# A change to a kernel

A Trainium2 kernel in raw Bass for eight cores. Each change is traced through the code before it is run; then its result is given, and at the end why.

## The inputs

From the reference program:

~~~python
kernel_name = 'mk_adj_resnorm_d2_adj_256_128d64'
~~~

The reference program's inputs, by name, type and shape, before any split over the cores:

~~~text
x: float32 [8, 2048, 256]
adj: int32 [2048, 2048]
L0_gnn_Wq: float32 [256, 256]
L0_gnn_bq: float32 [256]
L0_gnn_Wk: float32 [256, 256]
L0_gnn_bk: float32 [256]
L0_gnn_Wv: float32 [256, 256]
L0_gnn_bv: float32 [256]
L0_gnn_Wo: float32 [256, 256]
L0_gnn_bo: float32 [256]
L0_gnn_gamma: float32 [256]
L0_gnn_beta: float32 [256]
L1_gnn_W: float32 [256, 256]
L1_gnn_a: float32 [4, 128]
~~~

## The kernel

This version passes the check below. Parts that the changes do not touch are left out, as marked.

~~~python
from contextlib import ExitStack
import concourse.bass as bass
from concourse import mybir
ALU = mybir.AluOpType
ACT = mybir.ActivationFunctionType
AX = mybir.AxisListType
F32 = mybir.dt.float32
F16 = mybir.dt.float16
BF16 = mybir.dt.bfloat16
I32 = mybir.dt.int32
CORES = 8
P = 128
N, F = 2048, 256
H, D = 4, 64
CHUNK = 256
NC = N // CHUNK
NT = N // P
GROUP = 512
NG = N // GROUP
GT = GROUP // P
FT = F // P
DV = D + 1
DX = 2 * DV
HALF = N // 2
HT = HALF // P
CLIP = 80.0
EPS = 1e-5
SHIFT0 = 5.84
SHIFT1 = 8.3177661667
STEP = float(2 ** 30)
UNITS = NG * NC * H
PER_G = NC * H
STEPS = NG * NC
CTX_LAG, DEN_LAG, ADD_LAG = 4, 4, 5
PROBS, LOWS = 5, 4
LOW_EVERY = 8
SLOTS = 3
PIECES = 2 * H
PT = NT // 2
DMA = 16
def unit(k):
    return k // PER_G, k % PER_G // H, k % H
def adds_until(k):
    g, c, h = unit(k)
    return g * (PER_G - H) + ((c - 1) * H + h + 1 if c else 0)
def low_by_vector(k):
    return k % LOW_EVERY == LOW_EVERY - 1 or k == UNITS - 1
def lows(k):
    by_vector = sum(low_by_vector(i) for i in range(k + 1))
    return by_vector, k + 1 - by_vector
def piece(p, jt):
    if p < EARLY and jt < PT:
        return p
    h = PASSES[p][0]
    return W_PIECES.index((h, jt // PT, h))
def wide(p, jt):
    if p < H:
        return jt % 2 == 0 or p < EARLY and jt < PT
    return p >= LAST - 1 or jt % 2 == 0 or jt in (5, 11)
def narrow_before(m):
    return sum(not wide(p, jt) for p, jt in SEQ[:m])
def side_jobs():
    jobs = [(("V", 0, 0), 0, 1), (("V", 0, 1), 1, 1)]
# ... lines 64 to 67 left out
    for g in range(1, NG):
# ... lines 69 to 79 left out
        jobs += [(job, PER_G * g + u, n) for job, u, n in sorted(at, key=lambda a: a[1])]
    return jobs
FIRST_JOBS = [("Q", 0, 0), ("K", 0, 0), ("Q", 0, 1), ("K", 0, 1)]
SIDE_JOBS = side_jobs()
DRAIN_JOBS = [("T2", NG - 2, 0), ("T2", NG - 2, 1)]
NORM_JOBS = [("T1", NG - 1, 0), ("T1", NG - 1, 1), ("Wo", NG - 1, 0), ("Wo", NG - 1, 1)]
FILL_JOBS = [("AB", NG - 2, 0), ("Wh", NG - 2, 0), ("Wh", NG - 2, 1), ("AT", NG - 2, 0)]
LAST_JOBS = [("T2", NG - 1, 0), ("T2", NG - 1, 1), ("AB", NG - 1, 0), ("max", 0, 0), ("max", 1, 0),
             ("Wh", NG - 1, 0), ("Wh", NG - 1, 1), ("AT", NG - 1, 0)]
ORDER = FIRST_JOBS + [job for job, _, _ in SIDE_JOBS] + DRAIN_JOBS + NORM_JOBS + FILL_JOBS + LAST_JOBS
JOB = {job: i for i, job in enumerate(ORDER)}
PIECE_AT = {u + i: (job, i, n) for job, u, n in SIDE_JOBS for i in range(n)}
ENDED_AT = {u + n - 1: job for job, u, n in SIDE_JOBS}
SIDE = 6
PASSES = ([(0, 0, HT), (1, 0, HT), (0, HT, HT), (1, HT, HT), (2, 0, HT), (3, 0, HT), (2, HT, HT)] +
          [(H - 1, t, GT) for t in range(HT, NT, GT)])
LAST = len(PASSES) - 1
LOADS = LAST
EARLY = 2
SEQ = ([(p, jt) for p in range(EARLY) for jt in range(PT)] + [(p, jt) for p in range(EARLY) for jt in range(PT, NT)] +
       [(p, jt) for p in range(EARLY, len(PASSES)) for jt in range(NT)])
M_AT = {tile: m for m, tile in enumerate(SEQ)}
SCALE_AT = {M_AT[p, NT - 1] + 4: p for p in range(LAST)}
W_PIECES = [(0, 0, 2), (1, 0, 3), (0, 1, 0), (1, 1, 1), (0, 0, 0), (1, 0, 1), (2, 0, 2), (2, 1, 2), (3, 0, 3), (3, 1, 3)]
BY_VECTOR = (2, 3)
W_HIGH_AT = {19 + 8 * i: 4 + i for i in range(len(W_PIECES) - 4)}
ELU_AT = {(4, 5): 0, (4, 9): 1, (4, 13): 2, (5, 6): 3, (5, 12): 4, (6, 6): 5, (7, 9): 6, (8, 9): 7}
PROJECTED = ("Q", "K", "V")
PROJECTIONS = [job for job in ORDER if job[0] in PROJECTED]
QK = [job for job in PROJECTIONS if job[0] != "V"]
TURNS = [job for job in ORDER if job[0] in ("T1", "T2")]
def build(nc, xT, x, adjT, WqT, WkT, WvT, WoT, bq, bk, bv, bo, gamma, beta, W1, a1, out):
    with ExitStack() as ctx:
        def sb(name, shape, dt):
            return ctx.enter_context(nc.sbuf_tensor(name, shape, dt))
        def sem(name):
            return ctx.enter_context(nc.semaphore(name))
        edge = sb("edge", [P, NT, N], BF16)
        clip_hi = sb("clip_hi", [P, 2, 2, GROUP], BF16)
        adj_in = sb("adj_in", [P, 2, 2, GROUP], I32)
        xt_wh = sb("xt_wh", [P, NT * H * DV], F32)
        xk = sb("xk", [P, 2, GT, F], F32)
        w_t = sb("w_t", [P, 4, FT, F], F32)
# ... lines 123 to 158 left out
        gat_rden = sb("gat_rden", [P, HT], F32)
        sizes = {"q16": 4096, "k16": 4096, "v_hi": NC * H * DV, "v_lo": NC * H * D, "probs": PROBS * 1024, "low": LOWS * 512,
                 "parts": 1024, "ctx": 2048}
        sizes1 = {"w_hi": H * NT * DX // 2, "w_lo": H * NT * DX // 2, "steps": 2 * HALF, "g": 2 * HALF, "n": 2 * HALF,
                  "ctx1": NT * F, "prod_b": PT * DX}
        room = sb("room", [P, max(sum(sizes.values()), sum(sizes1.values()))], F32)
        place = {}
        for layer in (sizes, sizes1):
            at = 0
            for name, size in layer.items():
                place[name] = room[:, at:at + size]
                at += size
        q16 = place["q16"].bitcast(F16).rearrange("p (s k h n) -> p s k h n", s=2, k=2, h=H)
        k16 = place["k16"].bitcast(F16).rearrange("p (c h n) -> p c h n", c=NC, h=H)
        v_hi = place["v_hi"].bitcast(BF16).rearrange("p (c h t d) -> p c h t d", c=NC, h=H, t=2)
        v_lo = place["v_lo"].bitcast(F16).rearrange("p (c h t d) -> p c h t d", c=NC, h=H, t=2)
        probs = place["probs"].rearrange("p (u j n) -> p u j n", u=PROBS, j=2)
        probs_hi = place["probs"].bitcast(BF16).rearrange("p (u j n w) -> p u j n w", u=PROBS, j=2, w=2)[:, :, :, :, 1]
        probs_lo = place["low"].bitcast(F16).rearrange("p (u j n) -> p u j n", u=LOWS, j=2)
        parts = place["parts"].bitcast(F16).rearrange("p (s k n) -> p s k n", s=2, k=2)
        ctx0 = place["ctx"].rearrange("p (s t f) -> p s t f", s=2, t=GT)
        a_all = ctx0[:, 1, 0:2, :].rearrange("p t f -> p (t f)").rearrange("p (h s d) -> p h s d", h=H, s=2)
        wa_prod = ctx0[:, 1, 2:4, :].rearrange("p t (h d) -> p t h d", h=H)
        bv_all = ctx0[:, 1, 0, :].rearrange("p (f n) -> p f n", f=FT)
        x_t = xt_wh[:, 0:NG * FT * GROUP].rearrange("p (g f n) -> p g f n", g=NG, f=FT)
        turned = w_t[:, 1:3, :, :].rearrange("p w t f -> p (w t f)").rearrange("p (f n) -> p f n", f=FT)
        wh = xt_wh[:, :].rearrange("p (t h d) -> p t h d", t=NT, h=H)
        x1_all = xt_wh[:, 0:NT * F].rearrange("p (t f) -> p t f", f=F)
        w_hi = place["w_hi"].bitcast(BF16).rearrange("p (h t d) -> p h t d", h=H, t=NT)
        w_lo = place["w_lo"].bitcast(F16).rearrange("p (h t d) -> p h t d", h=H, t=NT)
        step_bufs = place["steps"].bitcast(BF16).rearrange("p (u n) -> p u n", u=4)
        g_bufs = place["g"].bitcast(BF16).rearrange("p (u n) -> p u n", u=4)
        n_bufs = place["n"].bitcast(BF16).rearrange("p (u n) -> p u n", u=4)
        ctx1 = place["ctx1"].rearrange("p (t f) -> p t f", f=F)
        prod_b = place["prod_b"]
        prod_a = xk[:, :, :, :].rearrange("p s t f -> p (s t f)")[:, 0:PT * DX]
        prod_0 = xt_wh[:, GT * (NG - 2) * H * DV:GT * (NG - 1) * H * DV].rearrange("p (t d) -> p t d", d=DX)
        prods = [b.rearrange("p (t d) -> p t d", d=DX) for b in (prod_a, prod_b)]
        elu_e = w_t[:, :, :, :].rearrange("p w t f -> p (w t f)").rearrange("p (u t d) -> p u t d", u=4, t=HT)
        gat_s = clip_hi[:, :, :, :].rearrange("p s j n -> p (s j n)").bitcast(F32)[:, 0:HT * DV].rearrange(
            "p (t d) -> p t d", d=DV)
        a_bc = adj_in[:, :, :, :].bitcast(F32).rearrange("p s j n -> p s (j n)")
        ps = ctx.enter_context(nc.psum_tensor("ps", [P, 8, 512], F32))
        a_dram = nc.dram_tensor("a_scratch", (NG, H, GROUP), F32, kind="Internal").ap()
        x1_dram = nc.dram_tensor("x1_scratch", (N, F), F32, kind="Internal").ap()
        s_wq = sem("wq_loaded")
        s_wk = sem("wk_loaded")
        s_b = sem("qkv_biases_loaded")
        s_wv = sem("wv_loaded")
        s_wl = sem("other_weights_loaded")
        s_xt = [sem(f"xt_loaded{g}") for g in range(NG)]
        s_xk = [sem(f"x_loaded{i}") for i in range(2)]
        s_adj = [sem(f"adj_loaded{i}") for i in range(2)]
        s_setup = sem("pool_setup")
        s_const = sem("consts_set")
        s_edge = sem("edge_made")
        s_ch = sem("clip_hi_made")
        s_s0 = sem("scores_filled")
        s_cl = sem("scores_clipped")
        s_e0 = sem("probs_made")
        s_lo_v = sem("probs_low_by_vector")
        s_lo_p = sem("probs_low_by_pool")
        s_o0 = sem("ctx_filled")
        s_rd = sem("rden_made")
        s_sc = sem("ctx_scaled")
        s_add = sem("ctx_added")
        s_fill = sem("side_filled")
        s_rs = sem("resid_made")
        s_hi = sem("projection_high_made")
        s_qkl = sem("qk_low_made")
        s_vl = sem("v_low_made")
        s_kst = [sem(f"k_stacked{p}") for p in range(FT)]
        s_qst = [sem(f"q_stacked{p}") for p in range(FT)]
        s_bv = sem("bv_on_all_columns")
        s_bias = sem("biases_made")
        s_wa = sem("wa_made")
        s_tt = sem("turned_copied")
        s_beta = sem("beta_added")
        s_mv = sem("means_and_variances")
        s_nst = sem("norm_factor_steps")
        s_lnf = sem("first_norm_factors")
        s_ln1 = sem("first_norm_applied")
        s_gam = sem("gamma_applied")
        s_z = sem("residual_added")
        s_ln2 = sem("second_norm_factors")
        s_x1 = sem("x1_made")
        s_x1s = sem("x1_stored")
        s_ab = sem("ab_copied")
        s_ar = sem("a_rows_made")
        s_as = sem("a_rows_stored")
        s_whc = sem("wh_copied")
        s_wh1 = sem("wh_ones_set")
        s_gv = sem("gat_vector")
        s_xy = sem("gat_exps")
        s_ge = sem("early_gat_vector")
# ... lines 254 to 275 left out
        def bank_of(job):
            return SIDE + JOB[job] % 2
        def copies_until(kind, g):
            return TURNS.index((kind, g, 1)) + 1
        def x1_t(g):
            if g == NG - 1:
                return turned
            return xt_wh[:, (2048, 3072, 3120)[g]:][:, 0:FT * GROUP].rearrange("p (f n) -> p f n", f=FT)
        def used(job):
            kind, g, i = job
            if kind in ("Q", "K"):
                return s_qkl, QK.index(job) + 1
            return {"V": (s_vl, 2 * g + i + 1), "bias": (s_bias, 1),
                    "T1": (s_tt, TURNS.index(job) + 1 if job in TURNS else 0),
                    "T2": (s_tt, TURNS.index(job) + 1 if job in TURNS else 0),
                    "Wo": (s_rs, 2 * g + i + 1), "Wh": (s_whc, 2 * g + i + 1),
                    "AB": (s_ab, g + 1), "AT": (s_ar, g + 1), "max": (s_gv, 2 * g + 2),
                    "early max": (s_ge, 2 * g + 2)}[kind]
        def prod(r):
            return prod_0 if r < EARLY else prods[r % 2]
        def piece_tiles(r):
            h, kh, place_h = W_PIECES[r]
            return slice(PT * kh, PT * kh + PT), h, place_h
        block = ctx.enter_context(nc.Block())
        @block.sync
        def _(sp):
            def load_adj(s):
                g, c = divmod(s, NC)
                if s >= 2:
                    sp.wait_ge(s_edge, s - 1)
                src = adjT[c * CHUNK:(c + 1) * CHUNK, g * GROUP:(g + 1) * GROUP].rearrange("(j p) n -> p j n", p=P)
                sp.dma_start(adj_in[:, s % 2, :, :], src).then_inc(s_adj[s % 2], DMA)
            def load_xt(g):
                src = xT[:, g * GROUP:(g + 1) * GROUP].rearrange("(f p) n -> p f n", p=P)
                sp.dma_start(x_t[:, g, :, :], src).then_inc(s_xt[g], DMA)
            def load_x(g):
                if g >= 2:
                    sp.wait_ge(s_x1s, DMA * (g - 1))
                    sp.wait_ge(s_fill, JOB["T2", g - 2, 1] + 1)
                src = x[g * GROUP:(g + 1) * GROUP, :].rearrange("(t p) f -> p t f", p=P)
                sp.dma_start(xk[:, g % 2, :, :], src).then_inc(s_xk[g % 2], DMA)
            def stack_k(tg, p):
                sp.wait_ge(s_qkl, QK.index(("K", tg, p)) + 1)
                for e in range(2):
                    for k in range(2):
                        sp.dma_start(k16[D * k:D * k + D, 2 * tg:2 * tg + 2, 2 * p + e, :],
                                     parts[D * e:D * e + D, 1, k, :].rearrange("p (c n) -> p c n", c=2)
                                     ).then_inc(s_kst[p], DMA)
            def stack_q(g, p):
                sp.wait_ge(s_qkl, QK.index(("Q", g, p)) + 1)
                if g >= 2:
                    sp.wait_ge(s_s0, PER_G * (g - 1))
                for e in range(2):
                    for k in range(2):
                        sp.dma_start(q16[D * k:D * k + D, g % 2, :, 2 * p + e, :],
                                     parts[D * e:D * e + D, 0, :, :]).then_inc(s_qst[p], DMA)
            def store_a(g):
                sp.wait_ge(s_ar, g + 1)
                sp.dma_start(a_dram[g].rearrange("h (t n) -> (h t) n", t=GT), a_rows[:, :]).then_inc(s_as, DMA)
            def store_x1(g):
                sp.wait_ge(s_x1, g + 1)
                dst = x1_dram[g * GROUP:(g + 1) * GROUP, :].rearrange("(t p) f -> p t f", p=P)
                sp.dma_start(dst, xk[:, g % 2, :, :]).then_inc(s_x1s, DMA)
            sp.dma_start(w_t[:, 0, :, :], WqT.rearrange("(t p) f -> p t f", p=P)).then_inc(s_wq, DMA)
# ... lines 340 to 346 left out
            def load_later(s):
                if s in (0, 1):
                    load_xt(2 + s)
                if s == 2:
                    sp.dma_start(w_t[:, 3, :, :], WoT.rearrange("(t p) f -> p t f", p=P)).then_inc(s_wl, DMA)
                    sp.dma_start(w1[:, :, :], W1.rearrange("(t p) f -> p t f", p=P)).then_inc(s_wl, DMA)
                    sp.dma_start(a_all, a1.rearrange("h (s d) -> h s d", s=2).partition_broadcast(P)).then_inc(s_wl, DMA)
                if s == 3:
                    for t, v in ((gamma_all, gamma), (beta_all, beta), (bias_all, bo)):
                        sp.dma_start(t[:, :], v.partition_broadcast(P)).then_inc(s_wl, DMA)
                if s in (4, 6):
                    load_x(s // 2 - 2)
# ... lines 359 to 376 left out
            def load_a(i):
                h, t0, _ = PASSES[i]
                half = t0 // HT
                if i >= 2:
                    sp.wait_ge(s_st, M_AT[i - 2, NT - 1] + 1)
                src = a_dram[2 * half:2 * half + 2, h, :].partition_broadcast(P)
                sp.dma_start(a_bc[:, i % 2, :].rearrange("p (g n) -> p g n", g=2), src).then_inc(s_abc[i % 2], DMA)
            store_x1(NG - 2)
            sp.wait_ge(s_edge, STEPS)
            sp.wait_ge(s_as, DMA * 2)
            for i in range(EARLY):
# ... lines 388 to 408 left out
        def _(pool):
            nc.gpsimd.memset(consts[:, 0:1], SHIFT0).then_inc(s_setup, 1)
            nc.gpsimd.memset(consts[:, 1:2], SHIFT1).then_inc(s_setup, 1)
            nc.gpsimd.memset(consts[:, 2:3], -CLIP).then_inc(s_setup, 1)
            nc.gpsimd.memset(v_hi[:, :, :, :, D:DV].rearrange("p c h t d -> p (c h t) d"), 1.0).then_inc(s_setup, 1)
            nc.gpsimd.memset(ident[:, :], 0.0).then_inc(s_setup, 1)
            nc.gpsimd.memset(ones[:, :], 1.0).then_inc(s_setup, 1)
# ... lines 416 to 419 left out
            def low0(k):
                pool.wait_ge(s_e0, k + 1)
                if k >= LOWS:
                    pool.wait_ge(s_o0, k - LOWS + 1)
                nc.gpsimd.tensor_tensor(probs_lo[:, k % LOWS, :, :], probs[:, k % PROBS, :, :], probs_hi[:, k % PROBS, :, :],
                                        ALU.subtract).then_inc(s_lo_p, 1)
            def add_to_x(g, row, i):
                two = slice(2 * i, 2 * i + 2)
                return nc.gpsimd.tensor_tensor(xk[:, g % 2, two, :], xk[:, g % 2, two, :],
                                               row[:, :].unsqueeze(1).to_broadcast([P, 2, F]), ALU.add)
            def add_beta(g, i):
                pool.wait_ge(s_rs, 2 * g + i + 1)
                add_to_x(g, beta_all, i).then_inc(s_beta, 1)
            def norm_out(g, part, i):
                z = ctx0[:, g % 2, 2 * i:2 * i + 2, :]
                if part == 0:
                    pool.wait_ge(s_ln1, 2 * g + i + 1)
                    nc.gpsimd.tensor_tensor(z, z, gamma_all[:, :].unsqueeze(1).to_broadcast([P, 2, F]),
                                            ALU.mult).then_inc(s_gam, 1)
                else:
                    pool.wait_ge(s_gam, 2 * g + i + 1)
                    pool.wait_ge(s_beta, 2 * g + i + 1)
                    nc.gpsimd.tensor_tensor(z, z, xk[:, g % 2, 2 * i:2 * i + 2, :], ALU.add).then_inc(s_z, 1)
            norms = 0
            def norm_factors(n, ready, at=0):
                nonlocal norms
                norms += 1
                of = slice(at, at + n)
                pool.wait_ge(s_mv, norms)
                nc.gpsimd.tensor_scalar(var[:, of], mv[:, of, 1], EPS, 1.0, ALU.add, ALU.mult).then_inc(s_nst, 1)
                nc.gpsimd.tensor_scalar(neg_mean[:, of], mv[:, of, 0], -1.0, 1.0, ALU.mult, ALU.mult).then_inc(s_nst, 1)
                pool.wait_ge(s_nst, 3 * norms)
                nc.gpsimd.tensor_tensor(rstd[:, of], var[:, of], neg_half[:, of], ALU.pow).then_inc(s_nst, 1)
                pool.wait_ge(s_nst, 3 * norms + 1)
                nc.gpsimd.tensor_tensor(shift[:, of], neg_mean[:, of], rstd[:, of], ALU.mult).then_inc(ready, 1)
            def ones_of_wh(g):
                pool.wait_ge(s_fill, JOB["Wh", g, 0] + 1)
                nc.gpsimd.memset(wh[:, GT * g:GT * g + GT, :, D:DV].rearrange("p t h d -> p (t h) d"),
                                 1.0).then_inc(s_wh1, 1)
# ... lines 459 to 488 left out
            def products_low(r):
                tiles, _, place_h = piece_tiles(r)
                pool.wait_ge(s_wh, r + 1)
                nc.gpsimd.tensor_tensor(w_lo[:, place_h, tiles, :], prod(r), w_hi[:, place_h, tiles, :],
                                        ALU.subtract).then_inc(s_wlo, 1)
            pool.wait_ge(s_xy0, 2)
            nc.gpsimd.tensor_scalar(gat_y0[:, :, :], gat_y0[:, :, :], -1.0, 0.0, ALU.mult, ALU.add).then_inc(s_y0, 1)
# ... lines 496 to 519 left out
            def fill(job):
                if JOB[job] >= 2:
                    pe.wait_ge(*used(ORDER[JOB[job] - 2]))
                return ps[:, bank_of(job), :]
# ... lines 524 to 539 left out
            def bias(job):
                o = fill(job)
                pe.wait_ge(s_wl, DMA * 6)
                pe.wait_ge(s_bv, 1)
                for f in range(FT):
                    last = nc.tensor.matmul(o[:, 0:F], bv_all[:, f, :], w_t[:, 3, f, :],
                                            start=(f == 0), stop=(f == FT - 1))
                last.then_inc(s_fill, 1)
            def turn(job):
                kind, g, f = job
                o = fill(job)
                if f == 0 and kind == "T1":
                    pe.wait_ge(s_const, 1)
                    pe.wait_ge(s_add, adds_until(PER_G * (g + 1) - 1))
                elif f == 0:
                    pe.wait_ge(s_x1, g + 1)
                src = (ctx0 if kind == "T1" else xk)[:, g % 2, :, :]
                for t in range(GT):
                    last = nc.tensor.transpose(o[:, t * P:t * P + P], src[:, t, f * P:f * P + P], ident[:, :])
                last.then_inc(s_fill, 1)
# ... lines 560 to 577 left out
            def node_scores(job, i, n):
                g = job[1]
                o = fill(job) if i == 0 else ps[:, bank_of(job), :]
                pe.wait_ge(s_tt, copies_until("T2", g))
                pe.wait_ge(s_wa, 1)
                for t in range(GT * i // n, GT * (i + 1) // n):
                    for f in range(FT):
                        last = nc.tensor.matmul(o[:, t * 2 * H:(t + 1) * 2 * H], x1_t(g)[:, f, t * P:t * P + P],
                                                wa[:, f, :, :], start=(f == 0), stop=(f == FT - 1))
                if i == n - 1:
                    last.then_inc(s_fill, 1)
            def rows_of_a(job):
                o = fill(job)
                pe.wait_ge(s_ab, job[1] + 1)
                nc.tensor.transpose(o[0:H * GT, 0:P], a_group[:, :], ident[:, :]).then_inc(s_fill, 1)
            def maximum(job):
                o = fill(job)
                ready = s_gv if job[0] == "max" else s_ge
                if job[1] == 0:
                    pe.wait_ge(ready, 1)
                    nc.tensor.transpose(o[0:H, 0:P], gat_max[:, :], ident[:, :]).then_inc(s_fill, 1)
                else:
                    pe.wait_ge(ready, 3)
                    nc.tensor.matmul(o[:, 0:H], ones[0:H, :], gat_diag[:, :], start=True,
                                     stop=True).then_inc(s_fill, 1)
            def side(job, i=0, n=1):
                kind = job[0]
                if kind in ("Wo", "Wh"):
                    by_tokens(job, i, n)
                elif kind in PROJECTED:
                    project(job, i, n)
                elif kind == "AB":
                    node_scores(job, i, n)
                else:
                    {"bias": bias, "T1": turn, "T2": turn, "AT": rows_of_a,
                     "max": maximum, "early max": maximum}[kind](job)
# ... lines 614 to 718 left out
        def _(act):
            def filled(job):
                act.wait_ge(s_fill, JOB[job] + 1)
                return ps[:, bank_of(job), :]
            def high(job):
                kind, g, i = job
# ... lines 725 to 735 left out
            def copy_turned(job):
                o = filled(job)
                dst = turned if job[0] == "T1" else x1_t(job[1])
                nc.scalar.activation(dst[:, job[2], :], o, ACT.Copy).then_inc(s_tt, 1)
            def copy_wh(job):
                kind, g, i = job
                o = filled(job)
                nc.scalar.activation(wh[:, GT * g + 2 * i:GT * g + 2 * i + 2, :, 0:D],
                                     o.rearrange("p (t h d) -> p t h d", t=2, h=H), ACT.Copy).then_inc(s_whc, 1)
            def copy_a(job):
                o = filled(job)
                if job[1] >= 1:
                    act.wait_ge(s_as, DMA * job[1])
                nc.scalar.activation(a_rows[:, :], o[0:H * GT, 0:P], ACT.Copy).then_inc(s_ar, 1)
            def side(job):
                use = {"Q": high, "K": high, "V": high, "T1": copy_turned, "T2": copy_turned, "Wh": copy_wh,
                       "AT": copy_a}.get(job[0])
                if use:
                    use(job)
            def exp0(k):
                act.wait_ge(s_cl, k + 1)
                nc.scalar.activation(probs[:, k % PROBS, :, :], probs[:, k % PROBS, :, :], ACT.Exp, scale=0.125,
                                     bias=consts[:, 0:1]).then_inc(s_e0, 1)
            def apply_norm(g, second, t):
                act.wait_ge(s_ln2 if second else s_lnf, g + 1)
                z = ctx0[:, g % 2, t, :]
                return nc.scalar.activation(xk[:, g % 2, t, :] if second else z, z, ACT.Identity,
                                            scale=rstd[:, t:t + 1], bias=shift[:, t:t + 1])
            def post(g, u):
                if u in (19, 20):
                    i = u - 19
                    apply_norm(g, False, 2 * i)
                    apply_norm(g, False, 2 * i + 1).then_inc(s_ln1, 1)
                if u in (31, 32):
                    i = u - 31
                    apply_norm(g, True, 2 * i)
                    last = apply_norm(g, True, 2 * i + 1)
                    if i == 1:
                        last.then_inc(s_x1, 1)
            def scale0(k):
# ... lines 776 to 782 left out
                for t in range(GT):
                    o = ps[:, 4 + k % 2, t * DV:t * DV + D]
                    last = nc.scalar.activation(o if c else ctx0[:, g % 2, t, h * D:h * D + D], o, ACT.Copy,
                                                scale=rden[:, k % 4, t:t + 1])
                last.then_inc(s_sc, 1)
            act.dma_start(w_t[:, 1, :, :], WkT.rearrange("(t p) f -> p t f", p=P)).then_inc(s_wk, DMA)
            for k, v in enumerate((bq, bk, bv)):
                act.dma_start(b_qkv[:, k, :], v).then_inc(s_b, DMA)
            act.dma_start(x_t[:, 1, :, :], xT[:, GROUP:2 * GROUP].rearrange("(f p) n -> p f n", p=P)).then_inc(s_xt[1], DMA)
            act.wait_ge(s_setup, 6)
            act.wait_ge(s_b, 3 * DMA)
# ... lines 794 to 816 left out
            def w_high(r):
                tiles, _, place_h = piece_tiles(r)
                act.wait_ge(s_pr, 2 * r + 2)
                if r >= EARLY and place_h >= H - EARLY:
                    act.wait_ge(s_o1, EARLY * PT)
                nc.scalar.activation(w_hi[:, place_h, tiles, :], prod(r), ACT.Copy).then_inc(s_wh, 1)
            def step(m):
                p, jt = SEQ[m]
                h, t0, n = PASSES[p]
                i = min(p, LOADS - 1)
                if jt == 0:
                    act.wait_ge(s_abc[i % 2], DMA * (i // 2 + 1))
                if m >= 4:
                    act.wait_ge(s_g, m - 3)
                at = t0 % HT * P
                nc.scalar.activation(step_bufs[:, m % 4, 0:n * P], a_bc[:, i % 2, at:at + n * P], ACT.Relu, scale=STEP,
                                     bias=b_step[:, h, jt:jt + 1]).then_inc(s_st, 1)
            def elu_exp(p):
                h, t0, n = PASSES[p]
                act.wait_ge(s_c1, p + 1)
                if p >= 4:
                    act.wait_ge(s_elu, p - 3)
                nc.scalar.activation(elu_e[:, p % 4, 0:n, :], ctx1[:, t0:t0 + n, h * D:h * D + D],
                                     ACT.Exp).then_inc(s_ee, 1)
            def result(t):
                act.wait_ge(s_ln3, max(t // GT, 1))
                done = nc.scalar.activation(x1_all[:, t, :], ctx1[:, t, :], ACT.Identity,
                                            scale=rstd[:, t % HT:t % HT + 1], bias=shift[:, t % HT:t % HT + 1])
                if t % GT == GT - 1:
                    done.then_inc(s_res, 1)
            def fit(p):
                h = PASSES[p][0]
                act.wait_ge(s_o1, (p + 1) * PT)
                act.wait_ge(s_xy, 5)
                for k0, k1, ns in ((0, 2, SLOTS), (2, 3, HT - 2 * SLOTS)):
                    o = ps[:, 3 * p + k0:3 * p + k1, 0:ns * DX].rearrange("p k (s d) -> p k s d", d=DX)
                    for i in range(2):
                        part = o[:, :, :, i * DV:(i + 1) * DV]
                        last = nc.scalar.activation(part, part, ACT.Copy, scale=gat_fit[:, i, h:h + 1])
                last.then_inc(s_fit, 1)
# ... lines 857 to 879 left out
            side(("Wh", NG - 1, 0))
            side(("Wh", NG - 1, 1))
            act.wait_ge(s_bst, 2)
            step(13)
            step(14)
            w_high(2)
            fit(0)
            step(15)
            w_high(3)
            for m in range(16, len(SEQ)):
                p, jt = SEQ[m]
                step(m)
                if m == 21:
                    side(("AT", NG - 1, 0))
                if m == 18:
                    fit(1)
                if m in W_HIGH_AT:
                    w_high(W_HIGH_AT[m])
                if (p, jt - 1) in ELU_AT:
                    elu_exp(ELU_AT[p, jt - 1])
                if p == LAST - 1 and jt >= NT - GT:
                    result(jt - NT + GT)
            for t in range(GT, 3 * GT):
                result(t)
            elu_exp(LAST)
            for t in range(NT - 2, NT):
                result(t)
        @block.vector
        def _(dve):
            steps = 0
            def did(instruction):
                nonlocal steps
                steps += 1
                return instruction.then_inc(s_dve, 1)
            def settled(but=0):
                dve.wait_ge(s_dve, steps - but)
            def filled(job):
                dve.wait_ge(s_fill, JOB[job] + 1)
                return ps[:, bank_of(job), :]
            def in_turns(a):
                return a.rearrange("p j n -> p n j")
            def make_edge(s):
                g, c = divmod(s, NC)
                dve.wait_ge(s_adj[s % 2], DMA * (s // 2 + 1))
                nc.vector.tensor_scalar(in_turns(edge[:, 2 * c:2 * c + 2, g * GROUP:(g + 1) * GROUP]),
                                        in_turns(adj_in[:, s % 2, :, :]), 0.0, 1.0, ALU.is_equal, ALU.subtract).then_inc(s_edge, 1)
            def low(job):
                kind, g, i = job
                dve.wait_ge(s_hi, PROJECTIONS.index(job) + 1)
                o = ps[:, bank_of(job), :]
                if kind == "V":
                    nc.vector.tensor_tensor(v_lo[:, 2 * g + i, :, :, :], o.rearrange("p (t h d) -> p h t d", t=2, h=H),
                                            v_hi[:, 2 * g + i, :, :, 0:D], ALU.subtract).then_inc(s_vl, 1)
                else:
                    s = "QK".index(kind)
                    nc.vector.scalar_tensor_tensor(out=parts[:, s, 1, :], in0=o, scalar=b_qkv[:, s, i:i + 1],
                                                   in1=parts[:, s, 0, :], op0=ALU.add,
                                                   op1=ALU.subtract).then_inc(s_qkl, 1)
            def finish_bias(job):
                o = filled(job)
                nc.vector.scalar_tensor_tensor(out=bias_all[:, :], in0=o[:, 0:F], scalar=float(NC),
                                               in1=bias_all[:, :], op0=ALU.mult, op1=ALU.add).then_inc(s_bias, 1)
            def make_clip(s):
                g, c = divmod(s, NC)
                dve.wait_ge(s_edge, s + 1)
                nc.vector.tensor_scalar(clip_hi[:, s % 2, :, :], edge[:, 2 * c:2 * c + 2, g * GROUP:(g + 1) * GROUP],
                                        -2 * CLIP, -CLIP, ALU.mult, ALU.add).then_inc(s_ch, 1)
            def make_wa(part):
                s = part // 2
                if part == 0:
                    dve.wait_ge(s_wl, DMA * 6)
                settled()
                for f in range(FT):
                    if part % 2 == 0:
                        last = nc.vector.tensor_tensor(wa_prod[:, f, :, :],
                                                       w1[:, f, :].rearrange("p (h d) -> p h d", h=H),
                                                       a_all[:, :, s, :], ALU.mult)
                    else:
                        last = nc.vector.tensor_reduce(wa[:, f, s, :], wa_prod[:, f, :, :], AX.X, ALU.add)
                if part < 3:
                    did(last)
                else:
                    last.then_inc(s_wa, 1)
                    nc.vector.tensor_copy(bv_all, b_qkv[:, 2, :].unsqueeze(2).to_broadcast([P, FT, P])).then_inc(s_bv, 1)
            def resid(job):
                kind, g, i = job
                o = filled(job)
                dve.wait_ge(s_xk[g % 2], DMA * (g // 2 + 1))
                two = slice(2 * i, 2 * i + 2)
                nc.vector.tensor_tensor(ctx0[:, g % 2, two, :], o.rearrange("p (t f) -> p t f", t=2),
                                        xk[:, g % 2, two, :], ALU.add).then_inc(s_rs, 1)
            def statistics(src, tiles, at=0):
                for i, t in enumerate(tiles):
                    did(nc.vector.bn_stats(stats[:, at + i, :], src[:, t, :]))
            def spread(n, at=0):
                settled()
                for t in range(at, at + n):
                    last = nc.vector.bn_aggr(mv[:, t, :], stats[:, t, :])
                last.then_inc(s_mv, 1)
            def copy_ab(job):
                g = job[1]
                o = filled(job)
                if g >= 1:
                    dve.wait_ge(s_fill, JOB["AT", g - 1, 0] + 1)
                by_part = o[:, 0:GT * 2 * H].rearrange("p (t s h) -> p s h t", s=2, h=H)
                for s in range(2):
                    nc.vector.tensor_copy(ab[:, s, :, GT * g:GT * g + GT], by_part[:, s, :, :])
                nc.vector.tensor_copy(a_group[:, :].rearrange("p (h t) -> p h t", h=H),
                                      by_part[:, 0, :, :]).then_inc(s_ab, 1)
            def greatest(part, kind, ready, tiles):
                if part == 0:
                    dve.wait_ge(s_ab, tiles.stop // GT)
                    nc.vector.tensor_reduce(gat_max[:, :], ab[:, 1, :, tiles], AX.X, ALU.max).then_inc(ready, 1)
                else:
                    o = filled((kind, 0, 0))
                    nc.vector.tensor_reduce(gat_max4[:, :], o[0:H, 0:P], AX.X, ALU.max).then_inc(ready, 1)
                    dve.wait_ge(ready, 2)
                    nc.vector.tensor_scalar(gat_diag[:, :], ident[0:H, 0:H], gat_max4[:, 0:1], None,
                                            ALU.mult).then_inc(ready, 1)
# ... lines 999 to 1016 left out
            def post_last():
# ... lines 1018 to 1029 left out
                for t in range(GT):
                    did(nc.vector.scalar_tensor_tensor(out=z[:, t, :], in0=z[:, t, :], scalar=mv[:, t, 0:1],
                                                       in1=gamma_all[:, :], op0=ALU.subtract, op1=ALU.mult))
                copy_ab(("AB", NG - 2, 0))
                settled()
# ... lines 1035 to 1046 left out
                for t in range(GT):
                    last = nc.vector.tensor_scalar(xk[:, g % 2, t, :], z[:, t, :], mv[:, t, 0:1],
                                                   rstd[:, t:t + 1], ALU.subtract, ALU.mult)
                last.then_inc(s_x1, 1)
            def beside0(k, j):
                g, u = divmod(k, PER_G)
                if g >= 1:
                    post(g - 1, u, j)
                if g >= 2:
                    post(g - 2, PER_G + u, j)
            def clip0(k):
                g, c, h = unit(k)
                dve.wait_ge(s_s0, k + 1)
                if h == 0:
                    dve.wait_ge(s_ch, g * NC + c + 1)
                if k >= PROBS:
                    dve.wait_ge(s_o0, k - PROBS + 1)
                nc.vector.scalar_tensor_tensor(out=probs[:, k % PROBS, :, :], in0=ps[:, 2 * (k % 2):2 * (k % 2) + 2, :],
                                               scalar=-CLIP, in1=clip_hi[:, (g * NC + c) % 2, :, :],
                                               op0=ALU.max, op1=ALU.min).then_inc(s_cl, 1)
            def low0(k):
                dve.wait_ge(s_e0, k + 1)
                if k >= LOWS:
                    dve.wait_ge(s_o0, k - LOWS + 1)
                nc.vector.tensor_tensor(probs_lo[:, k % LOWS, :, :], probs[:, k % PROBS, :, :], probs_hi[:, k % PROBS, :, :],
                                        ALU.subtract).then_inc(s_lo_v, 1)
            def invert0(k):
                dve.wait_ge(s_o0, k + 1)
                if k >= 4:
                    dve.wait_ge(s_sc, k - 3)
                nc.vector.reciprocal(rden[:, k % 4, :], ps[:, 4 + k % 2, D:GT * DV:DV]).then_inc(s_rd, 1)
            def add0(k):
                g, c, h = unit(k)
                dve.wait_ge(s_sc, k + 1)
                if c >= 2:
                    dve.wait_ge(s_add, adds_until(k - H))
                acc = ctx0[:, g % 2, :, h * D:h * D + D]
                o = ps[:, 4 + k % 2, 0:GT * DV].rearrange("p (t d) -> p t d", d=DV)[:, :, 0:D]
                nc.vector.tensor_tensor(acc, o, acc, ALU.add).then_inc(s_add, 1)
            def products(r):
                tiles, h, _ = piece_tiles(r)
                dve.wait_ge(s_wlo, EARLY)
                dve.wait_ge(s_wh1, NG)
                dve.wait_ge(s_whc, 2 * NG)
                dve.wait_ge(s_x1s, DMA * NG)
                dve.wait_ge(s_fill, JOB["T2", NG - 1, 1] + 1)
                for i, f in enumerate((gat_x, gat_y)):
                    nc.vector.tensor_tensor(prod(r)[:, :, i * DV:(i + 1) * DV], wh[:, tiles, h, :],
                                            f[:, h, tiles].unsqueeze(2).to_broadcast([P, PT, DV]),
                                            ALU.mult).then_inc(s_pr, 1)
            def products_low(r):
                tiles, _, place_h = piece_tiles(r)
                dve.wait_ge(s_wh, r + 1)
                nc.vector.tensor_tensor(w_lo[:, place_h, tiles, :], prod(r), w_hi[:, place_h, tiles, :],
                                        ALU.subtract).then_inc(s_wlo, 1)
            def mask1(m):
                p, jt = SEQ[m]
                _, t0, n = PASSES[p]
                made = narrow_before(m)
                there = edge[:, jt, t0 * P:(t0 + n) * P]
                dve.wait_ge(s_st, m + 1)
                if m >= 4:
# ... lines 1109 to 1115 left out
            def scale1(p):
                h, first, n = PASSES[p]
                o = ps[:, 3 * (p % 2):3 * (p % 2) + 3, 0:SLOTS * DX].rearrange("p k (s d) -> p k s d", d=DX)
                full = n // SLOTS
                pieces = ((0, full, SLOTS), (full, full + 1, n - full * SLOTS))
                dve.wait_ge(s_o1, M_AT[p, NT - 1] + 1)
                settled()
                for k0, k1, ns in pieces:
# ... lines 1124 to 1126 left out
                    did(nc.vector.tensor_tensor(gat_s[:, t0:t1, :].rearrange("p (k s) d -> p k s d", s=ns),
                                                o[:, k0:k1, 0:ns, DV:DX],
                                                cb.unsqueeze(3).to_broadcast([P, k1 - k0, ns, DV]), ALU.mult))
                settled()
                for k0, k1, ns in pieces:
                    t0 = k0 * SLOTS
                    gs = gat_s[:, t0:t0 + (k1 - k0) * ns, :].rearrange("p (k s) d -> p k s d", s=ns)
                    did(nc.vector.tensor_tensor(gs, o[:, k0:k1, 0:ns, 0:DV], gs, ALU.add))
                settled()
                did(nc.vector.tensor_scalar(gat_den[:, 0:n], gat_s[:, 0:n, D], 1e-37, None, ALU.max))
                settled()
                did(nc.vector.reciprocal(gat_rden[:, 0:n], gat_den[:, 0:n]))
                settled()
                nc.vector.tensor_tensor(ctx1[:, first:first + n, h * D:h * D + D], gat_s[:, 0:n, 0:D],
                                        gat_rden[:, 0:n].unsqueeze(2).to_broadcast([P, n, D]),
                                        ALU.mult).then_inc(s_c1, 1)
            def elu(p):
                h, t0, n = PASSES[p]
                tiles, cols = slice(t0, t0 + n), slice(h * D, h * D + D)
                e, o = elu_e[:, p % 4, 0:n, :], ctx1[:, tiles, cols]
                if p == 0:
                    dve.wait_ge(s_x1m, 1)
                dve.wait_ge(s_ee, p + 1)
                did(nc.vector.scalar_tensor_tensor(out=e, in0=e, scalar=1.0, in1=x1_all[:, tiles, cols],
                                                   op0=ALU.min, op1=ALU.add))
                settled()
                nc.vector.scalar_tensor_tensor(out=o, in0=o, scalar=0.0, in1=e,
                                               op0=ALU.max, op1=ALU.add).then_inc(s_elu, 1)
            def beside1(m):
                p, jt = SEQ[m]
                if m in SCALE_AT:
                    scale1(SCALE_AT[m])
                if (p, jt) in ELU_AT:
                    elu(ELU_AT[p, jt])
                if (p, jt) in ((LAST - 2, 11), (LAST - 2, 13)):
                    i = jt // 2 - 5
                    dve.wait_ge(s_elu, 6)
                    statistics(ctx1, range(GT * i, GT * i + GT), GT * i)
                if (p, jt) == (LAST - 1, 0):
                    spread(HT)
                if (p, jt) == (LAST, 11):
                    dve.wait_ge(s_elu, LAST)
                    statistics(ctx1, range(2 * GT, 3 * GT))
                if (p, jt) == (LAST, 12):
                    dve.wait_ge(s_ln3, 1)
                    spread(GT)
            make_edge(0)
            make_clip(0)
            dve.wait_ge(s_b, 3 * DMA)
            for job in FIRST_JOBS:
                low(job)
            for k in range(UNITS):
                s = k // H + 1
                beside0(k, 0)
                clip0(k)
                beside0(k, 1)
                if k and low_by_vector(k - 1):
                    low0(k - 1)
                if k >= ADD_LAG and unit(k - ADD_LAG)[1]:
                    add0(k - ADD_LAG)
                if k >= DEN_LAG:
                    invert0(k - DEN_LAG)
                beside0(k, 2)
                if k % H == 1 and s < STEPS:
                    make_edge(s)
                if k % H == 2 and s < STEPS:
                    make_clip(s)
                if ENDED_AT.get(k - 1) in PROJECTIONS:
                    low(ENDED_AT[k - 1])
                if 19 <= k < 23:
                    make_wa(k - 19)
                if k == 27:
                    finish_bias(("bias", 0, 0))
            for k in range(UNITS, UNITS + ADD_LAG):
                add0(k - ADD_LAG)
                if k - DEN_LAG < UNITS:
                    invert0(k - DEN_LAG)
                if k == UNITS:
                    low0(UNITS - 1)
                if k == UNITS + 1:
                    o = filled(("early max", 1, 0))
                    nc.vector.tensor_copy(gat_b0[:, :], o[:, 0:H]).then_inc(s_ge, 1)
                    dve.wait_ge(s_ge, 4)
                    nc.vector.tensor_tensor(gat_nd0[:, :, :], gat_b0[:, :].unsqueeze(2).to_broadcast([P, H, PT]),
                                            ab[:, 1, :, 0:PT], ALU.subtract).then_inc(s_ge, 1)
            early = GT * (NG - 2)
            dve.wait_ge(s_ab, NG - 2)
# ... lines 1214 to 1231 left out
            dve.wait_ge(s_gv, 4)
            top = gat_b[:, :].unsqueeze(2).to_broadcast([P, H, NT])
            nc.vector.tensor_tensor(gat_nd[:, :, :], top, ab[:, 1, :, :], ALU.subtract).then_inc(s_gv, 1)
            nc.vector.tensor_tensor(gat_c[:, :, :], top, ab[:, 0, :, :], ALU.add).then_inc(s_gv, 1)
            nc.vector.tensor_tensor(gat_less[:, :], gat_b0[:, :], gat_b[:, :], ALU.subtract).then_inc(s_gv, 1)
            dve.wait_ge(s_xy, 3)
            did(nc.vector.tensor_scalar(gat_y[:, :, :], gat_y[:, :, :], -1.0, None, ALU.mult))
# ... lines 1239 to 1259 left out
def kernel(x, adj, L0_gnn_Wq, L0_gnn_bq, L0_gnn_Wk, L0_gnn_bk, L0_gnn_Wv, L0_gnn_bv, L0_gnn_Wo, L0_gnn_bo,
# ... lines 1261 to 1264 left out
    def by_partition(v):
        return _np.ascontiguousarray(_np.asarray(v).reshape(FT, P).T)
    def across(w):
        return _np.ascontiguousarray(_np.asarray(w).T)
    x = _np.asarray(x)
    shared = {"adjT": across(adj), "WqT": across(L0_gnn_Wq), "WkT": across(L0_gnn_Wk), "WvT": across(L0_gnn_Wv),
# ... lines 1271 to 1276 left out
    args = [nc.dram_tensor(n, maps[0][n].shape, mybir.dt.from_np(maps[0][n].dtype), kind="ExternalInput").ap()
            for n in names]
    args.append(nc.dram_tensor("out", (N, F), F32, kind="ExternalOutput").ap())
    build(nc, *args)
    r = _run(nc, maps, core_ids=list(range(CORES)))
    return _np.stack([r.results[i]["out"] for i in range(CORES)], axis=0)
~~~

## The check

Each version is built for the chip and then run in the instruction-level simulator with its race detector on. The run must end, and the outputs must be finite and agree with the reference within bounds. A version can fail by a data race, a semaphore race, a deadlock, NaN or inf, wrong values, a read of memory that it has not written, or a refusal by the build. The simulator fills memory that was never written with NaN and refuses most reads of bytes that still belong to an earlier tile.

## Change 1, to the kernel above

~~~diff
--- before.py
+++ after.py
@@ -916,13 +916,11 @@
             def filled(job):
                 dve.wait_ge(s_fill, JOB[job] + 1)
                 return ps[:, bank_of(job), :]
-            def in_turns(a):
-                return a.rearrange("p j n -> p n j")
             def make_edge(s):
                 g, c = divmod(s, NC)
                 dve.wait_ge(s_adj[s % 2], DMA * (s // 2 + 1))
-                nc.vector.tensor_scalar(in_turns(edge[:, 2 * c:2 * c + 2, g * GROUP:(g + 1) * GROUP]),
-                                        in_turns(adj_in[:, s % 2, :, :]), 0.0, 1.0, ALU.is_equal, ALU.subtract).then_inc(s_edge, 1)
+                nc.vector.tensor_scalar(edge[:, 2 * c:2 * c + 2, g * GROUP:(g + 1) * GROUP], adj_in[:, s % 2, :, :],
+                                        0.0, 1.0, ALU.is_equal, ALU.subtract).then_inc(s_edge, 1)
             def low(job):
                 kind, g, i = job
                 dve.wait_ge(s_hi, PROJECTIONS.index(job) + 1)
~~~

### Trace

1. The diff has two parts, both in the vector block.
 - Hunk part a: the helper `in_turns(a)`, which returned `a.rearrange("p j n -> p n j")`, is deleted.
 - Hunk part b: `make_edge(s)` writes `edge[:, 2 * c:2 * c + 2, g * GROUP:(g + 1) * GROUP]` and reads `adj_in[:, s % 2, :, :]` directly. The scalars 0.0 and 1.0, the ops `ALU.is_equal, ALU.subtract`, the wait on `s_adj[s % 2]` and the increment of `s_edge` stay. No PSUM bank is touched.

2. Part a: does a remaining line need the deleted name? In the printed code, `in_turns` occurs in its definition and twice in `make_edge`, and part b removes both uses. Parts of the block, such as `mask1`, `post` and `post_last`, are partly left out, so their hidden lines cannot be searched. Printed slices of the same kind, in `make_clip`, `clip0` and `low0`, use plain order. No printed line is left with an undefined name.

3. Part b, shapes. `edge` is [128, 16, 2048] BF16, and the slice is [128, 2, 512] with steps 2048 and 1 elements. `adj_in` is [128, 2, 2, 512] I32, and `adj_in[:, s % 2, :, :]` is [128, 2, 512] with steps 512 and 1. Formerly both were [128, 512, 2] with the last two dims swapped. Does any element change partner? Old pair: (n, j) with (n, j). New pair: (j, n) with (j, n). Both map `adj_in[p, s%2, j, n]` to `edge[p, 2c+j, g*512+n]`. The mapping is identical.

4. Values. For adj = 0, is_equal gives 1 and 1 - 1 = 0. For adj nonzero, it gives 0 - 1 = -1. Both are exact in BF16. `make_clip` then computes -160 * 0 - 80 = -80, or 160 - 80 = 80, as before. The op is per element and carries no accumulator, so order cannot alter a result.

5. Hand run of the buffers.
 - s = 0: g = 0, c = 0, waits `s_adj[0]` >= 16, writes edge tiles 0-1, columns 0-511, and `s_edge` becomes 1.
 - s = 1, issued at k = 1: waits `s_adj[1]` >= 16, tiles 2-3, `s_edge` becomes 2.
 - s = 17: g = 2, c = 1, waits `s_adj[1]` >= 16 * 9 = 144, tiles 2-3, columns 1024-1535.
 - s = 31, issued at k = 121: g = 3, c = 7, waits `s_adj[1]` >= 256, tiles 14-15, columns 1536-2047, `s_edge` reaches 32 = `STEPS`.
 The bytes written and read per trip are the same set as before.

6. Can the refill overtake the read in the new order? `load_adj(s)` has `sp.wait_ge(s_edge, s - 1)` for s >= 2. Load 2 into half 0 waits for `s_edge` >= 1, the completion of `make_edge(0)`. Load 31 waits for 30, which means `make_edge(29)` is complete. The wait is on whole-instruction completion, so the order inside the instruction does not matter. Two loads on one adj semaphore are also separated by this wait. The later reuse as `a_bc` is preceded by `sp.wait_ge(s_edge, STEPS)`.

7. Can a reader of `edge` see an unfinished part? `make_clip(s)` has `dve.wait_ge(s_edge, s + 1)` even though it is on the same engine; the Trainium skill's page on VectorE says that DRAIN does not make a same-engine read-after-write safe. A faster or different sweep changes nothing there. The printed layer-1 reads are in `mask1`, partly left out. They come after the same increments as before.

8. Is the instruction legal, and does a perf mode disturb it? It has one SBUF input and one SBUF output, with 4-byte input and 2-byte output. The slice starts are multiples of 512 elements, so they are aligned. The partition comes from dim 0 with a one-row step. Later dims stay within the row: (2c+1) * 2048 + 2047 is at most 32767 of 32768. `make_clip` reads the same edge pattern on the same engine. The 2x_2P mode needs outermost dims that are even, or odd and equal: here they are even, 2 for the output, and 2 (or 1024 if merged) for the input. A split gives 512 and 512 elements on both sides, in matching halves. The source and destination are different tensors, so the overlap hazard of that mode does not arise.

9. Neighbours and hangs. The VectorE hang clause needs an instruction with two SBUF tensor inputs in different quadrants; this one has one tensor input and starts at partition 0. A lock on the shared port pair only delays GpSimd; no count or wait depends on that delay. SBUF size is unchanged.

10. Weighing: no fault was found. The riskiest access is the reordered read of `adj_in` against the refill of the same half, closed by `sp.wait_ge(s_edge, s - 1)`; the reordered write of `edge` is closed by `dve.wait_ge(s_edge, s + 1)`. The only residue is an unseen use of `in_turns`. The forecast is that the version passes with identical values.

Verdict before the run: it passes the check (chance of passing: 96 in 100).

### Result

The version passed the check. It also gave the right result on a Trainium2 chip.

## Why change 1 passed

A near version failed with a data race:

~~~text
PsumBankConflict: PSUM bank conflict (core 0): DVE READ(ps) and the earlier PE WRITE(ps) both use PSUM bank 4, partitions 0-31, and nothing orders them: the earlier instruction is PE instruction #137 and engine DVE is only synchronized with PE instructions through #120.
Prior Instruction I-966 :  PE Matmult out=[dt.float32@ps_set+2178:[[4096, 128], [1, 65]]] in=[dt.bfloat16@room_set+16644:[[45120, 128], [1, 65]], dt.float16@room_set+37184:[[45120, 128], [1, 128]]] start_tensor_calc=False stop_tensor_calc=False tile_size=(128, 128) tile_position=(0, 0) 
[cut]
~~~

From that version to this one:

~~~diff
--- before.py
+++ after.py
@@ -200,5 +200,4 @@
         a_bc = adj_in[:, :, :, :].bitcast(F32).rearrange("p s j n -> p s (j n)")
         ps = ctx.enter_context(nc.psum_tensor("ps", [P, 8, 512], F32))
-        one = ps[:, 4, GT * DV:GT * DV + 2]
         a_dram = nc.dram_tensor("a_scratch", (NG, H, GROUP), F32, kind="Internal").ap()
         x1_dram = nc.dram_tensor("x1_scratch", (N, F), F32, kind="Internal").ap()
@@ -213,5 +212,4 @@
         s_setup = sem("pool_setup")
         s_const = sem("consts_set")
-        s_one = sem("one_set")
         s_edge = sem("edge_made")
         s_ch = sem("clip_hi_made")
@@ -922,8 +920,6 @@
                 g, c = divmod(s, NC)
                 dve.wait_ge(s_adj[s % 2], DMA * (s // 2 + 1))
-                nc.vector.scalar_tensor_tensor(out=edge[:, 2 * c:2 * c + 2, g * GROUP:(g + 1) * GROUP],
-                                               in0=adj_in[:, s % 2, :, :], scalar=0.0,
-                                               in1=one[:, :].unsqueeze(2).to_broadcast([P, 2, GROUP]),
-                                               op0=ALU.is_equal, op1=ALU.subtract).then_inc(s_edge, 1)
+                nc.vector.tensor_scalar(edge[:, 2 * c:2 * c + 2, g * GROUP:(g + 1) * GROUP], adj_in[:, s % 2, :, :],
+                                        0.0, 1.0, ALU.is_equal, ALU.subtract).then_inc(s_edge, 1)
             def low(job):
                 kind, g, i = job
@@ -1173,6 +1169,4 @@
                     dve.wait_ge(s_ln3, 1)
                     spread(GT)
-            nc.vector.memset(one, 1.0).then_inc(s_one, 1)
-            dve.wait_ge(s_one, 1)
             make_edge(0)
             make_clip(0)
~~~

The edit only swaps the sweep order of one VectorE instruction. Both operands go from `p n j` back to `p j n`, so `adj_in[p, s%2, j, n]` still lands in `edge[p, 2c+j, g*512+n]`.

The place most easily broken is the half of `adj_in` being refilled. `sp.wait_ge(s_edge, s - 1)` holds each load until the instruction that read that half has completed, whatever its inner order. `dve.wait_ge(s_edge, s + 1)` guards `make_clip`.

The near version used the same plain order but took its subtrahend from `one = ps[:, 4, GT * DV:GT * DV + 2]`, columns 260 and 261 of PSUM bank 4. That bank also holds the context sums of even units. The PE write in the message starts at 2178 = 4 * 512 + 130 and covers columns 130 to 194. No column is shared, but bank and partitions are.

`make_edge` waits only for `s_adj`, so nothing orders it after that matmul. The message names only a DVE read of `ps`. The passing version keeps every other VectorE read of `ps` and drops only the one in `make_edge`, so `make_edge` is the reader. The deciding rule, from the message and the Trainium skill's PSUM page, is that two engines are kept apart by bank and quadrant, not by address. The immediate `1.0` removes the PSUM operand. The remaining printed VectorE readers of that bank wait first: `invert0` on `s_o0`, `add0` on `s_sc`, and `scale1`, whose odd passes use banks 3 to 5, on `s_o1`.

The trace in hindsight. The forecast was right. Step 3 decided it by pairing elements before and after, with steps 6 and 7 closing the refill and the readers by named waits. The recount agrees: `make_edge(31)` falls at k = 121, the `s_adj` waits are 16, 144 and 256, and the last row offset is 32767. Step 2 rested on left-out lines for an unseen use of `in_turns`; the successful build and run settle that. Step 9 tested the instruction only as the first of the hanging pair, not as a later one in a 2-port mode; the chip run, which gave the right result, showed no hang.

To carry over. When a VectorE instruction's access order is changed, check that input and output are permuted alike and that whole-instruction waits guard the refill and the readers. When a constant is moved into PSUM, check every other engine's use of that whole bank, not only of its columns.
